# A change to a kernel

A Trainium2 kernel in Tile. Each change is traced through the code before it is run; then its result is given, and at the end why.

## The inputs

From the reference program:

~~~python
kernel_name = 'mk_conv_preact_d4_conv_nchw64_d0df46'
~~~

The reference program's inputs, by name, type and shape:

~~~text
x: float32 [4, 64, 256, 256]
L0_conv_w_in: float32 [384, 64]
L0_conv_w_dw: float32 [384, 1, 3, 3]
L0_conv_fft_filter: float32 [384, 1, 1, 8, 5]
L0_conv_w_out: float32 [64, 192]
L1_conv_kernel: float32 [64, 64, 3, 3]
L2_conv_core: float32 [64, 64, 1, 1]
L2_conv_periphery: float32 [8]
L2_conv_threshold: float32 [1]
L2_conv_scale: float32 [1]
L3_conv_weights1: float32 [64, 64, 16, 16, 2]
L3_conv_weights2: float32 [64, 64, 16, 16, 2]
~~~

## The kernel

This version passes the check below. Parts that the changes do not touch are left out, as marked.

~~~python
from contextlib import ExitStack
from itertools import count
import numpy as np
import concourse.bass as bass
import concourse.tile as tile
from concourse import mybir
from concourse._compat import with_exitstack
F32 = mybir.dt.float32
U32 = mybir.dt.uint32
AF = mybir.ActivationFunctionType
ALU = mybir.AluOpType
PSUM = bass.MemoryType.PSUM
DRAM = bass.MemoryType.DRAM
C = 64
# ... lines 15 to 17 left out
GROUPS = 32
EPS = 1e-5
def _patch_dft():
    p = PATCH
    h, w = np.meshgrid(np.arange(p), np.arange(p), indexing="ij")
    rows, pick = [], []
    for kw in range(p // 2 + 1):
        edge = kw in (0, p // 2)
        for kh in range(p // 2 + 1 if edge else p):
            ang = 2 * np.pi * (kh * h + kw * w) / p
            sel = np.zeros((p, p // 2 + 1))
# ... lines 29 to 31 left out
            rows.append(np.cos(ang).ravel())
            pick.append(sel.ravel())
            if not (edge and kh in (0, p // 2)):
                rows.append(np.sin(ang).ravel())
                pick.append(sel.ravel())
    fwd = np.array(rows)
    inv = np.linalg.inv(fwd)
    pick = np.array(pick)
    twice = lambda m: np.concatenate([m, m], 0)
    return twice(fwd.T), twice(inv.T), twice(pick).T
def _fno_dft(H, W):
    m = MODES
    kh = np.concatenate([np.arange(m), np.arange(-m, 0)])
    kw = np.arange(m)
    ah = 2 * np.pi * np.outer(np.arange(H), kh) / H
    eh = np.stack([np.cos(ah), -np.sin(ah)], -1).reshape(128, H // 128, 4 * m)
    aw = 2 * np.pi * np.outer(np.arange(W), kw) / W
    cw, sw = np.cos(aw), np.sin(aw)
    ew = np.stack([np.concatenate([cw, -sw], 1), np.concatenate([sw, cw], 1)], 1)
    ew = ew.reshape(W // 128, 128, 2, 2 * m)
    ei = np.stack([np.cos(ah), -np.sin(ah)], 0).transpose(2, 0, 1)
    ei = ei.reshape(2, m, 2, H).transpose(2, 1, 0, 3).reshape(2 * m, 2, H)
    ck = np.where(kw == 0, 1.0, 2.0)[:, None] / (H * W)
    iw = np.concatenate([ck * cw.T, -ck * sw.T], 0)
    return eh, ew, ei, np.concatenate([iw] * 4, 0)
def _constants(H, W):
    f_blk, b_blk, pick = _patch_dft()
# ... lines 59 to 64 stand in the diff
    avg32 = (g32[:, None] == g32[None, :]) / np.sum(g32 == 0)
    chan = np.arange(128) % C
# ... lines 67 to 73 stand in the diff
def _layouts(i):
    order = np.r_[0:128, HID : HID + 128, 128:HID, HID + 128 : 2 * HID]
    a = {k: np.asarray(v) for k, v in i.items()}
    out = {
        "x": a["x"],
        "w_in": a["L0_conv_w_in"][order].T,
        "w_dw": a["L0_conv_w_dw"].reshape(2 * HID, 9)[order].reshape(3, 128, 9).transpose(1, 0, 2),
# ... lines 81 to 84 left out
        "peri": np.broadcast_to(a["L2_conv_periphery"], (128, 8)),
        "thr": np.broadcast_to(a["L2_conv_threshold"], (128, 1)),
        "scl": np.broadcast_to(a["L2_conv_scale"], (128, 1)),
        "wf": np.stack([a["L3_conv_weights1"], a["L3_conv_weights2"]])
# ... lines 89 to 91 left out
    return {k: np.ascontiguousarray(v) for k, v in out.items()}
class _Net:
    def __init__(self, ctx, tc, a):
        self.tc, self.nc, self.a = tc, tc.nc, a
        self.B, _, self.H, self.W = a["x"].shape
        nc = self.nc
        cp = self.cp = ctx.enter_context(tc.tile_pool(name="const", bufs=1))
        self.sp = ctx.enter_context(tc.tile_pool(name="stat", bufs=2))
        dp = ctx.enter_context(tc.tile_pool(name="scratch", bufs=1, space=DRAM))
# ... lines 101 to 104 left out
        self.ident = self.load("c_ident")
        self.avg = self.load("c_avg")
        self.avg32, self.sel32 = self.load("c_avg32"), self.load("c_sel32")
        self.slots = ctx.enter_context(tc.tile_pool(name="slot", bufs=2))
# ... lines 109 to 113 left out
    def load(self, name, pool=None):
        src = self.a[name]
        t = (pool or self.cp).tile(list(src.shape), F32, name=f"sb_{name}")
        self.nc.sync.dma_start(t, src)
        return t
    def after(self, dma, ins):
        why = mybir.DependencyInfo(mybir.DependencyClass.Sync, mybir.DependencyReason.DATA)
        self.tc.add_manual_dep(dma.ins, ins.ins.name, why, reason="pace")
    def slot(self, k, name):
        return self.slots.tile([128, 11, self.W + 2], F32, tag=f"y{k}", name=name)
    def next_norms(self):
        for parts in list(self.norms):
            if next(parts, self) is self:
                self.norms.remove(parts)
    def stats_tile(self, name, n):
        return self.sp.tile([128, self.H // 2, 6], F32, tag="bst", name=name)[:, 0:n]
# ... lines 130 to 151 stand in the diff
        nc.gpsimd.tensor_tensor(r, v, self.mhalf, ALU.pow)
        nc.vector.scalar_tensor_tensor(nb, gm, -1.0, r, ALU.mult, ALU.mult)
    def group_norm32_parts(self, n, b, bst):
        nc, sp, avg, sel = self.nc, self.sp, self.avg32, self.sel32
        mv = sp.tile([128, 2, 2], F32, tag="mv2", name=f"mv{n}_{b}")
        for k in range(2):
            nc.vector.bn_aggr(mv[:, k, :], bst[:, k].rearrange("p n s -> p (n s)"))
        yield
        ps = self.small(f"gn{n}_{b}")
        nc.tensor.matmul(ps[:, 0:2], avg, mv[:, :, 0], start=True, stop=True)
        rn = sp.tile([128, 2, 2], F32, tag="rn2", name=f"rn{n}_{b}")
        gm = sp.tile([128, 2], F32, tag="gm2", name=f"gm{n}_{b}")
        nc.vector.tensor_copy(gm, ps[:, 0:2])
        d = sp.tile([128, 2], F32, tag="gd2", name=f"gd{n}_{b}")
        nc.vector.tensor_sub(d, mv[:, :, 0], gm)
        nc.vector.tensor_mul(d, d, d)
        nc.vector.tensor_add(d, d, mv[:, :, 1])
        yield
        ps2 = self.small(f"gv{n}_{b}")
        nc.tensor.matmul(ps2[:, 0:2], avg, d, start=True, stop=True)
        v = sp.tile([128, 2], F32, tag="gv2", name=f"gvs{n}_{b}")
        nc.vector.tensor_scalar(v, ps2[:, 0:2], EPS, None, ALU.add)
        for k in range(2):
            nc.gpsimd.tensor_tensor(rn[:, k, 0:1], v[:, k : k + 1], self.mhalf, ALU.pow)
        nc.vector.scalar_tensor_tensor(rn[:, :, 1], gm, -1.0, rn[:, :, 0], ALU.mult, ALU.mult)
        yield
        ps3 = self.small(f"gr{n}_{b}")
# ... lines 179 to 184 left out
            dst, src, AF.Identity, bias=self.nb[n][p0:p1, b : b + 1], scale=self.r[n][p0:p1, b : b + 1]
        )
    def layer0(self, dst):
        with ExitStack() as ctx:
            self._layer0(ctx, dst)
    def _layer0(self, ctx, dst):
# ... lines 191 to 200 stand in the diff
        Q = 32
# ... lines 202 to 221 stand in the diff
        p_v, p_g, p_h = pool("l0v", 2), pool("l0g", 1), pool("l0h", 2)
        fdft, bdft = self.load("c_fdft", cp), self.load("c_bdft", cp)
        pick, filt = self.load("c_pick", cp), self.load("filt", cp)
        wdw = self.load("w_dw", cp)
        ps = small("psf")
        nc.tensor.matmul(ps[:, :384], pick, filt, start=True, stop=True)
        flt = cp.tile([128, 1, 384], F32, name="flt")
        nc.vector.tensor_copy(flt[:, 0, :], ps[:, :384])
        win = cp.tile([128, 384], F32, name="win")
        for s in range(2):
            nc.sync.dma_start(win[halves[s]], a["w_in"])
        wout = cp.tile([128, 4, C], F32, name="wout")
        for k in range(4):
            nc.sync.dma_start(wout[quarters[k]], a["w_out"][0:128].rearrange("(g q) o -> q g o", q=Q))
        woutc = cp.tile([128, C], F32, name="woutc")
        for s in range(2):
            nc.sync.dma_start(woutc[halves[s]], a["w_out"][128:HID])
        eye = cp.tile([128, Q], F32, name="eye")
        nc.vector.tensor_copy(eye, self.ident[:, 0:Q])
        for k in range(1, 4):
            nc.vector.tensor_add(eye, eye, self.ident[:, k * Q : (k + 1) * Q])
        diag = cp.tile([128, 2, 9, Q], F32, name="diag")
        for t in range(2):
            for k in range(9):
                nc.vector.tensor_scalar(diag[:, t, k, :], eye, wdw[:, t, k : k + 1], None, ALU.mult)
        place = lambda t: divmod(t, NJ)
        exists = lambda t: 0 <= t < NS
        x0, xns, xT, xf, ups, yt, lt, vt, ht, rt, po, bst1, gt = ({} for _ in range(13))
        def load_x(t, *sides, ins=None):
            b, j = place(t)
            if t not in x0:
                x0[t] = p_x.tile([128, 8, HW2], F32, tag="x", name=f"x0_{t}")
            for s in sides:
                d = nc.sync.dma_start(
                    x0[t][halves[s]], a["x"][b, :, 8 * j : 8 * j + 8, s * HW2 : (s + 1) * HW2]
                )
                if ins:
                    self.after(d, ins)
        def rows_of(t):
            b, j = place(t)
            if j > 0:
                return [(b, 8 * j - 2, 0, 4)]
            parts = [(b - 1, H - 2, 0, 1)] if t > 0 else []
            return parts + ([(b, 0, 1, 4)] if t < NS else [])
        def load_r(t, *sides, ins=None):
            if t not in rt:
                rt[t] = p_r.tile([128, 4, 2, HW2], F32, tag="r", name=f"r0_{t}")
            for b, row, lo, hi in rows_of(t):
                for s in sides:
                    d = nc.sync.dma_start(
                        rt[t][halves[s], lo:hi].rearrange("p k r w -> p (k r) w"),
                        a["x"][b, :, row : row + 2 * (hi - lo), s * HW2 : (s + 1) * HW2],
                    )
                    if ins:
                        self.after(d, ins)
        def normalize_x(t):
            if not exists(t):
                return
            xn = xns[t] = p_xn.tile([128, HW2 // 16, 2, 8, 8], F32, tag="xn", name=f"xn_{t}")
            self.normalize(
# ... lines 282 to 297 stand in the diff
                        nc.tensor.matmul(
                            ps[halves[s], n, k], x[halves[n], k, halves[s]], fdft[halves[n]], start=True, stop=True
# ... lines 300 to 315 stand in the diff
                y = self.slot(i, f"y{i}_{t}")
                nc.gpsimd.memset(y[:, :, 0 : W + 2 : W + 1], 0.0)
                if place(t)[1] == 0:
                    nc.gpsimd.memset(y[:, 0:3, 1 : W + 1], 0.0)
                ys.append(y)
        def copy_y(t):
            if place(t)[1] > 0:
                for y, z in zip(yt[t], yt[t - 1]):
                    nc.scalar.copy(y[:, 0:3, 1 : W + 1], z[:, 8:11, 1 : W + 1])
        def last_y(t):
            ls = lt[t] = []
            for i in range(3):
                y = p_l.tile([128, 4, W + 2], F32, tag=f"l{i}", name=f"l{i}_{t}")
                nc.gpsimd.memset(y[:, :, 0 : W + 2 : W + 1], 0.0)
# ... lines 330 to 338 stand in the diff
                        for c in range(2):
                            nc.tensor.matmul(
                                ps[halves[c], n, s, :, k, :],
                                up[halves[n], s, k, i * 128 + c * C : i * 128 + (c + 1) * C],
                                bdft[halves[n]], start=True, stop=True,
                            )
            for s in range(2):
                w0 = 1 + s * HW2 + g * 64
                nc.scalar.copy(
                    yt[t][i][:, 3:11, w0 : w0 + 64].rearrange("p r (k n w) -> p n r k w", k=4, n=2), ps[:, :, s]
                )
        def chunks_of(t):
            return range(1) if t == NS else range(4)
# ... lines 352 to 382 stand in the diff
            return [(0, 2, lt[t][2], 0)] + ([(2, 8, yt[t][2], 2)] if t < NS else [])
        def vector_tap(t, k):
            dy, dx = divmod(k, 3)
            if k == 0:
                vt[t] = p_v.tile([128, 8, W], F32, tag="v", name=f"v_{t}")
            for lo, hi, y, r in spans_of(t):
                v, s = vt[t][:, lo:hi], y[:, r + dy : r + dy + hi - lo, dx : dx + W]
# ... lines 390 to 393 left out
        def vector_gelu(t, m):
            rows = 2 if t == NS else 8
            if t not in vt or 4 * m >= rows:
                return
            r = slice(4 * m, min(4 * m + 4, rows))
            g = gt[m] = p_g.tile([128, 4, W], F32, tag="g", name=f"g_{t}_{m}")[:, 0 : r.stop - r.start]
            nc.scalar.activation(g[halves[1]], vt[t][halves[0], r], AF.Gelu)
        def vector_gate(t, m):
            if m in gt:
# ... lines 403 to 411 stand in the diff
                        j = 2 * m + z
                        if j not in chunks_of(t):
                            continue
                        for s in range(2):
                            nc.tensor.matmul(
                                po[t][m][halves[s], z, 0:W].rearrange("p (r w) -> p r w", r=2), woutc[halves[m]],
                                v[halves[m], 2 * j : 2 * j + 2, s * HW2 : (s + 1) * HW2],
                                start=True, stop=False, tile_position=(m * C, s * C),
                            )
            h = ht[t]
            for g in groups:
                for j in chunks_of(t):
                    for s in range(2):
                        nc.tensor.matmul(
                            po[t][j // 2][halves[s], j % 2, 0:W].rearrange("p (r w) -> p r w", r=2),
                            wout[quarters[j], g, :], h[quarters[j], g, :, s * HW2 : (s + 1) * HW2],
                            start=False, stop=(g == 3), tile_position=(j * Q, s * C),
                        )
        def add_residual(t):
            ps, r = po.pop(t), rt[t]
            for b, row, lo, hi in rows_of(t):
                for m in range(2):
                    k = slice(max(lo, 2 * m), min(hi, 2 * m + 2))
                    if k.start < k.stop:
                        z = slice(k.start - 2 * m, k.stop - 2 * m)
                        rk = r[:, k].rearrange("p k r w -> p k (r w)")
                        nc.vector.tensor_add(rk, rk, ps[m][:, z, 0:W])
        def finish(t):
            r = rt[t]
            for b, row, lo, hi in rows_of(t):
# ... lines 442 to 445 left out
                if row + 2 * (hi - lo) == H:
                    self.norms.append(self.group_norm_parts(1, b, bst1.pop(b)))
        def store(t, *sides, ins=None):
            if t not in rt:
                return
            for b, row, lo, hi in rows_of(t):
                for s in sides:
                    d = nc.gpsimd.dma_start(
                        dst[b][:, row : row + 2 * (hi - lo), s * HW2 : (s + 1) * HW2],
                        rt[t][halves[s], lo:hi].rearrange("p k r w -> p (k r) w"),
                    )
                    if ins:
                        self.after(d, ins)
        def vector_taps(t, *ks):
# ... lines 460 to 470 stand in the diff
                b, j = place(k)
                if k not in st:
                    st[k] = p_st.tile([128, 4, W], F32, tag="st", name=f"st{b}_{j}")
                for s in sides:
# ... lines 475 to 486 stand in the diff
        st, left, bst0s = {}, {}, {}
        ordered = tc.manual_schedule(
            engines={
                mybir.EngineType.PE, mybir.EngineType.DVE, mybir.EngineType.Activation, mybir.EngineType.SP
            }
        )
        with ordered:
            for t in range(3):
# ... lines 495 to 582 stand in the diff
                    done.pop(k, None)
    def layer1(self, src, dst):
        with ExitStack() as ctx:
            self._layer1(ctx, src, dst)
    def _layer1(self, ctx, src, dst):
        tc, nc, a, B, H, W = self.tc, self.nc, self.a, self.B, self.H, self.W
        pool = lambda name, bufs, **k: ctx.enter_context(tc.tile_pool(name=name, bufs=bufs, **k))
        cp, p_t = pool("l1c", 1), pool("l1t", 2)
        p_s, p_o, pp = pool("l1s", 2), pool("l1o", 3), pool("l1p", 1, space=PSUM)
        turn = count()
        def pair(name):
            return pp.tile([128, 2, 512], F32, tag=f"p{next(turn) % 4}", name=name)
        self.small = lambda name: pair(name)[:, 0, :]
        rows2 = lambda t: t.rearrange("p s (r w) -> p s r w", r=2)
        W1 = W + 1
        halves = [slice(0, C), slice(C, 128)]
# ... lines 599 to 603 left out
        xt, ts, ms, sums, outs, bst = {}, {}, {}, {}, {}, {}
        def load(n):
            if n >= NI:
                return
            b, r0 = its[n]
            x = xt[n] = self.slot(n % 2, f"x1_{n}")[:, 0:10, 0:W]
            for s in range(2):
                top = r0 + 8 * s - 1
                i0, i1 = max(0, -top), min(10, H - top)
                nc.sync.dma_start(x[halves[s], i0:i1], src[b][:, top + i0 : top + i1, :])
        for n in range(3):
            load(n)
        wk = cp.tile([128, 3, 3, C], F32, name="wk")
        for s in range(2):
            nc.sync.dma_start(wk[halves[s]], a["k3"])
# ... lines 619 to 639 left out
        def transform(n, *which):
# ... lines 641 to 646 left out
            for i in which:
# ... lines 648 to 654 left out
        def product(n, i):
            m = ms[n, i] = pair(f"m{i}_{n}")
            tiles = [(s, j) for s in range(2) for j in range(2)]
            for dx in range(3):
                for s, j in tiles:
                    nc.tensor.matmul(
                        rows2(m)[halves[j], s], gs[i][halves[s], dx, :],
                        ts[n][halves[s], i, 2 * j : 2 * j + 2, dx : dx + W],
                        start=(dx == 0), stop=(dx == 2 and i in (1, 2)),
                    )
            if i in (0, 3):
                r = 1 if i == 0 else 2
                for s, j in tiles:
                    nc.tensor.matmul(
                        rows2(m)[halves[j], s], self.ident[halves[s], halves[s]],
                        xt[n][halves[s], r + 4 * j : r + 4 * j + 3 : 2], start=False, stop=True,
                    )
        def fetch(n):
            t = sums[n, 1] = p_s.tile([128, 2, 512], F32, tag="s1", name=f"s1_{n}")
            nc.scalar.copy(t, ms.pop((n, 1)))
        def middle(n):
            m1, m2 = sums.pop((n, 1)), ms.pop((n, 2))
# ... lines 677 to 679 left out
        def result(n, i):
# ... lines 681 to 683 left out
            nc.vector.tensor_add(
                outs[n][:, :, r : r + 3 : 2], rows2(ms.pop((n, i))), rows2(sums.pop((n, i)))
            )
        def finish(n):
# ... lines 688 to 690 left out
            if b not in bst:
                bst[b] = self.stats_tile(f"bst2_{b}", H * W // 1024)
            o = outs.pop(n)
            for s in range(2):
                for i in (0, 2):
                    nc.vector.bn_stats(bst[b][:, r0 // 4 + i + s, :], o[:, s, i : i + 2].rearrange("p r w -> p (r w)"))
            v = dst[b][:, r0 : r0 + 16, :].rearrange("c (s j r) w -> j c s r w", s=2, j=2)
            for j in range(2):
                nc.gpsimd.dma_start(v[j], o[halves[j]])
            if r0 + 16 == H:
                self.norms.append(self.group_norm_parts(2, b, bst.pop(b)))
# ... lines 702 to 705 left out
        ):
# ... lines 707 to 709 left out
            for n in range(NI):
                load(n + 3)
# ... lines 712 to 723 left out
                self.next_norms()
                xt.pop(n)
                ts.pop(n)
# ... lines 727 to 730 left out
    def _layer2(self, ctx, src, dst):
        tc, nc, a, B, H, W = self.tc, self.nc, self.a, self.B, self.H, self.W
        pool = lambda name, bufs, **k: ctx.enter_context(tc.tile_pool(name=name, bufs=bufs, **k))
        cp, p_q = pool("l2c", 1), pool("l2q", 5)
        p_z, p_m, p_s, p_r = pool("l2z", 1), pool("l2m", 2), pool("l2s", 4), pool("l2r", 3)
        p_d, pp = pool("l2d", 1), pool("l2p", 1, space=PSUM)
        turn = count()
        def pair(name):
            return pp.tile([128, 2, 512], F32, tag=f"p{next(turn) % 4}", name=name)
        self.small = lambda name: pair(name)[:, 0, :]
        rows2 = lambda t: t.rearrange("p z (r w) -> p z r w", r=2)
        Q = 32
        W1 = W + 1
        halves = [slice(0, C), slice(C, 128)]
        quarters = [slice(k * Q, (k + 1) * Q) for k in range(4)]
        xns = [self.slot(k, f"xn2_{k}_{i}")[:, 0:10] for i, k in enumerate((1, 2, 2))]
# ... lines 747 to 751 left out
        xt, xn, rt, q, masks, sels, po, bst = ({} for _ in range(8))
        def load(n, g, s, ins=None):
            if n >= NI:
                return
            b, r0 = its[n]
            if s == 0:
                xt[n, g] = self.slot(((2 * n + g) % 3) % 2, f"x2_{n}_{g}")[:, 0:10, 0:W]
            top = r0 + 16 * g + 8 * s - 1
            i0, i1 = max(0, -top), min(10, H - top)
            d = nc.sync.dma_start(xt[n, g][halves[s], i0:i1], src[b][:, top + i0 : top + i1, :])
            if ins:
                self.after(d, ins)
        for n, g in ((0, 0), (0, 1), (1, 0)):
            for s in range(2):
                load(n, g, s)
        ones = cp.tile([128, Q], F32, name="ones")
        nc.vector.memset(ones, 1.0)
        peri, thr, scl = self.load("peri", cp), self.load("thr", cp), self.load("scl", cp)
# ... lines 770 to 772 left out
        for s in range(2):
            nc.sync.dma_start(wc[halves[s]], a["core"])
        eye = cp.tile([128, Q], F32, name="eye2")
        nc.vector.tensor_copy(eye, self.ident[:, 0:Q])
        for k in range(1, 4):
            nc.vector.tensor_add(eye, eye, self.ident[:, k * Q : (k + 1) * Q])
# ... lines 779 to 781 left out
        taps = [divmod(k, 3) for k in range(9) if k != 4]
# ... lines 783 to 787 left out
        def load_r(n, h, g, ins=None):
            if n >= NI:
                return
            if g == 0:
                rt[n, h] = p_r.tile([128, 2, 2, 2 * W], F32, tag="r", name=f"r2_{n}_{h}")
            for j in range(4):
                d = nc.sync.dma_start(rt[n, h][quarters[j], g], outer(src, n, h, j)[:, g])
                if ins:
                    self.after(d, ins)
# ... lines 797 to 826 left out
        parts = ((0, 0, 1), (0, 0, 0), (1, 1, 0), (1, 0, 0), (2, 1, 1), (2, 0, 0), (3, 1, 0), (3, 0, 1))
        def divergence(n, g, loads={}):
# ... lines 829 to 831 left out
            for m, (k, r, o) in enumerate(parts):
                for h in range(2):
                    for j in range(4):
                        ins = nc.tensor.matmul(
# ... lines 836 to 866 left out
        def tap(ps, w, n, h, dy, dx, **flags):
            for g in range(2):
                for k in range(2):
                    i = 2 * g + k
                    for j in range(4):
                        ins = nc.tensor.matmul(
                            rows2(ps[g])[quarters[j], k], w[quarters[i]],
                            z[quarters[i], h, 2 * j + dy : 2 * j + dy + 2, dx : dx + W],
                            tile_position=(i * Q, j * Q), **flags,
# ... lines 876 to 883 left out
        def periphery(n, h, loads={}):
            ps = po["o", n, h] = [pair(f"one_{n}_{h}_{g}") for g in range(2)]
            for k, (dy, dx) in enumerate(taps):
                ins = tap(ps, wp[:, k], n, h, dy, dx, start=(k == 0), stop=(k == 7))
# ... lines 888 to 894 left out
        def add_residual(n, h):
            for g in range(2):
                r = rt[n, h][:, g]
                nc.vector.tensor_add(r, r, sels.pop((n, h, g)))
            for j in range(4):
                for g in range(2):
                    nc.gpsimd.dma_start(outer(dst, n, h, j)[:, g], rt[n, h][quarters[j], g])
# ... lines 902 to 967 left out
    def _layer3(self, ctx, src, dst):
        tc, nc, a, B, H, W = self.tc, self.nc, self.a, self.B, self.H, self.W
# ... lines 970 to 972 left out
        CC, NK = 4, 2
        NX, NY = 6, 7
        turn = count()
        def load(b, c0, name, pool=None):
            if pool is None:
                x = self.slot(next(turn) % 3, name).rearrange("p r w -> p (r w)")[:, 0 : CC * NH * W]
                x = x.rearrange("p (c n w) -> p c n w", c=CC, n=NH)
            else:
                x = pool.tile([128, CC, NH, W], F32, tag="x", name=name)
            nc.sync.dma_start(
                x.rearrange("p c n w -> p c (n w)"),
                src[b][c0 : c0 + CC].rearrange("c (p n) w -> p c (n w)", n=NH),
            )
            return x
# ... lines 987 to 994 left out
        halves = [slice(0, C), slice(C, 128)]
        with ExitStack() as c2:
            p_w = pool(c2, "l3w", 3)
            p_ah, p_a = pool(c2, "l3ah", 1), pool(c2, "l3a", 3)
# ... lines 999 to 1001 left out
            self.small = lambda name: ps_m.tile([128, 512], F32, tag="m", name=name)
# ... lines 1003 to 1005 left out
            for b in range(B):
# ... lines 1007 to 1038 left out
                for n in range(NW):
                    for ri in range(2):
                        for g in range(4):
                            nc.tensor.matmul(
# ... lines 1043 to 1045 left out
                                tile_position=(0, 32 * g),
# ... lines 1047 to 1086 left out
        with ExitStack() as c2:
# ... lines 1088 to 1090 left out
            parts = [(B - 1, c0) for c0 in range(C - NX * CC, C, CC)]
# ... lines 1092 to 1104 left out
            for i, (b, c0) in enumerate(parts):
# ... lines 1106 to 1112 left out
                for o0 in range(c0, c0 + CC, 4):
# ... lines 1114 to 1121 left out
                    for o in range(4):
                        q = slice(32 * o, 32 * o + 32)
                        psy = ps_y.tile([128, NH, W], F32, tag="y", name=f"psy3_{b}_{o0}_{o}")
                        for n in range(NH):
                            nc.tensor.matmul(
                                psy[:, n, :], z[q, n], iw[q, :], start=True, stop=True,
                                tile_position=(32 * o, 0),
# ... lines 1129 to 1143 left out
def kernel(**inputs):
    import concourse.bacc as bacc
    from concourse.bass_utils import run_bass_kernel_spmd
    B, _, H, W = inputs["x"].shape
# ... lines 1148 to 1158 left out
~~~

## The check

Each version is built for the chip and then run in the instruction-level simulator with its race detector on. The run must end, and the outputs must be finite and agree with the reference within bounds. A version can fail by a data race, a semaphore race, a deadlock, NaN or inf, wrong values, a read of memory that it has not written, or a refusal by the build. The simulator fills memory that was never written with NaN and refuses most reads of bytes that still belong to an earlier tile. Tile gives a tile its slot at its first write; tiles of one tag take their slots in the order in which the code first writes them, while other ready work may be reordered; a deadlock over slots is found when the kernel is built.

## Change 1, to the kernel above

~~~diff
--- before.py
+++ after.py
@@ -59,6 +59,9 @@
     eh, ew, ei, iw = _fno_dft(H, W)
     grp = (np.arange(128) % C) // (C // GROUPS)
     avg = (grp[:, None] == grp[None, :]) / np.sum(grp == 0)
+    grpp = np.arange(128) // 2 // (C // GROUPS)
+    avgp = (grpp[:, None] == grpp[None, :]) / np.sum(grp == 0)
+    avgx = (grpp[:, None] == grp[None, :]) / np.sum(grp == 0)
     half = np.arange(128) // C
     ones = half[:, None] == half[None, :]
     g32 = (np.arange(128) % 32) // (C // GROUPS)
@@ -67,7 +70,7 @@
     sel32 = np.stack([np.arange(128)[:, None] + 32 * k == chan[None, :] for k in range(2)], 1)
     sel32[32:] = False
     out = {
-        "c_ident": np.eye(128), "c_avg32": avg32, "c_sel32": sel32, "c_fdft": f_blk, "c_bdft": b_blk, "c_pick": pick, "c_avg": avg,
+        "c_ident": np.eye(128), "c_avg32": avg32, "c_sel32": sel32, "c_fdft": f_blk, "c_bdft": b_blk, "c_pick": pick, "c_avg": avg, "c_avgp": avgp, "c_avgx": avgx,
         "c_ones": ones, "c_eh": eh, "c_ew": ew, "c_ei": ei, "c_iw": iw,
     }
     return {k: np.ascontiguousarray(v, dtype=np.float32) for k, v in out.items()}
@@ -130,22 +133,27 @@
     def group_norm(self, *args):
         for _ in self.group_norm_parts(*args):
             pass
-    def group_norm_parts(self, n, b, bst):
+    def group_norm_parts(self, n, b, bst, avg=None):
+        same, moved = avg or (self.avg, self.avg)
         nc, sp = self.nc, self.sp
         mv = sp.tile([128, 2], F32, tag="mv", name=f"mv{n}_{b}")
         nc.vector.bn_aggr(mv, bst.rearrange("p n s -> p (n s)"))
         yield
         ps = self.small(f"gn{n}_{b}")
-        nc.tensor.matmul(ps[:, 0:1], self.avg, mv[:, 0:1], start=True, stop=True)
+        nc.tensor.matmul(ps[:, 0:1], same, mv[:, 0:1], start=True, stop=True)
+        if moved is not same:
+            nc.tensor.matmul(ps[:, 1:2], moved, mv[:, 0:1], start=True, stop=True)
         gm = sp.tile([128, 1], F32, tag="gm", name=f"gm{n}_{b}")
         nc.vector.tensor_copy(gm, ps[:, 0:1])
         d = sp.tile([128, 1], F32, tag="gd", name=f"gd{n}_{b}")
         nc.vector.tensor_sub(d, mv[:, 0:1], gm)
         q = sp.tile([128, 1], F32, tag="gq", name=f"gq{n}_{b}")
         nc.vector.scalar_tensor_tensor(q, d, d, mv[:, 1:2], ALU.mult, ALU.add)
+        if moved is not same:
+            nc.vector.tensor_copy(gm, ps[:, 1:2])
         yield
         ps2 = self.small(f"gv{n}_{b}")
-        nc.tensor.matmul(ps2[:, 0:1], self.avg, q, start=True, stop=True)
+        nc.tensor.matmul(ps2[:, 0:1], moved, q, start=True, stop=True)
         v = sp.tile([128, 1], F32, tag="gv", name=f"gvs{n}_{b}")
         nc.vector.tensor_scalar(v, ps2[:, 0:1], EPS, None, ALU.add)
         r, nb = self.r[n][:, b : b + 1], self.nb[n][:, b : b + 1]
@@ -191,10 +199,9 @@
         tc, nc, a, B, H, W = self.tc, self.nc, self.a, self.B, self.H, self.W
         pool = lambda name, bufs, **k: ctx.enter_context(tc.tile_pool(name=name, bufs=bufs, **k))
         pp = pool("l0p", 1, space=PSUM)
-        turn = count()
-        def pair(name):
-            return pp.tile([128, 2, 512], F32, tag=f"p{next(turn) % 4}", name=name)
-        small = self.small = lambda name: pair(name)[:, 0, :]
+        def pair(tag, name):
+            return pp.tile([128, 2, 512], F32, tag=f"p{tag}", name=name)
+        small = self.small = lambda name: pair(2, name)[:, 0, :]
         HW2 = W // 2
         NJ = H // 8
         NS = B * NJ
@@ -202,20 +209,21 @@
         halves = [slice(0, C), slice(C, 128)]
         quarters = [slice(k * Q, (k + 1) * Q) for k in range(4)]
         src_t = a["x"].rearrange("b c (j s r) w -> b c j s r w", r=4, s=2)
-        def input_stats(t, k, bst):
+        def input_stats(t, k, bst, *which):
             tf = t.rearrange("p r w -> p (r w)")
             n = 4 * W // 512
-            for i in range(n):
+            for i in which or range(n):
                 nc.vector.bn_stats(bst[:, k * n + i, :], tf[:, i * 512 : (i + 1) * 512])
         new_bst0 = lambda b: self.sp.tile([128, NJ * 4 * W // 512, 6], F32, tag="bst0", name=f"bst0_{b}")
-        with tc.tile_pool(name="l0i", bufs=12) as p_i:
+        with tc.tile_pool(name="l0i", bufs=12) as p_i, tc.tile_pool(name="l0a", bufs=1) as p_a:
             bst0 = new_bst0(0)
+            flat = a["x"][0].rearrange("c (s h) w -> (c s) (h w)", s=2)
+            avgs = [self.load(name, p_a) for name in ("c_avgp", "c_avgx")]
             for k in range(NJ):
                 t = p_i.tile([128, 4, W], F32, tag="st", name=f"st_{k}")
-                for s in range(2):
-                    nc.sync.dma_start(t[halves[s]], src_t[0, :, k, s])
+                nc.sync.dma_start(t.rearrange("p r w -> p (r w)"), flat[:, 4 * W * k : 4 * W * (k + 1)])
                 input_stats(t, k, bst0)
-            self.group_norm(0, 0, bst0)
+            self.group_norm(0, 0, bst0, avgs)
         cp = pool("l0c", 1)
         p_st, p_x, p_r, p_xn = pool("l0st", 2), pool("l0x", 2), pool("l0r", 2), pool("l0xn", 1)
         p_T, p_f, p_u, p_l = pool("l0xT", 1), pool("l0xf", 2), pool("l0up", 2), pool("l0l", 1)
@@ -282,16 +290,16 @@
                 xn.rearrange("p k n r w -> p r (k n) w"),
                 x0.pop(t).rearrange("p r (m w) -> p r m w", w=8), 0, place(t)[0],
             )
-        def transpose_x(t):
+        def transpose_x(t, tag):
             xn = xns.pop(t)
-            ps = pair(f"psT_{t}").rearrange("p z (k m) -> p (z k) m", m=128)
+            ps = pair(tag, f"psT_{t}").rearrange("p z (k m) -> p (z k) m", m=128)
             for k in range(8):
                 nc.tensor.transpose(ps[:, k, :], xn[:, k].rearrange("p n r w -> p (n r w)"), self.ident)
             xT[t] = p_T.tile([128, 8, 128], F32, tag="xT", name=f"xT_{t}")
             nc.scalar.copy(xT[t], ps)
-        def transform_x(t):
+        def transform_x(t, tag):
             x = xT.pop(t)
-            ps = pair(f"psF_{t}").rearrange("p n (k m) -> p n k m", m=C)
+            ps = pair(tag, f"psF_{t}").rearrange("p n (k m) -> p n k m", m=C)
             for k in range(8):
                 for n in range(2):
                     for s in range(2):
@@ -300,16 +308,19 @@
                         )
             xf[t] = p_f.tile([128, 2, 8, C], F32, tag="xf", name=f"xf_{t}")
             nc.scalar.copy(xf[t], ps)
-        def expand(t, g, k):
-            if k == 0:
+        def expand(t, g, s, k, tag):
+            if not exists(t):
+                return [], lambda: None
+            if (t, g) not in ups:
                 ups[t, g] = p_u.tile([128, 2, 4, 384], F32, tag="up", name=f"up_{t}_{g}")
-            ps = pair(f"psu_{t}_{g}_{k}")
-            for s in range(2):
-                for n in range(2):
-                    nc.tensor.matmul(
-                        ps[halves[n], s, 0:384], xf[t][halves[s], n, 4 * g + k], win[halves[s]], start=True, stop=True
-                    )
-            nc.vector.tensor_mul(ups[t, g][:, :, k, :], ps[:, :, 0:384], flt.broadcast_to([128, 2, 384]))
+            ps = pair(tag, f"psu_{t}_{g}_{s}_{k}")[:, :, 0:384]
+            def give(n, i):
+                nc.tensor.matmul(
+                    ps[halves[n], i], xf[t][halves[s], n, 4 * g + k + i], win[halves[s]], start=True, stop=True
+                )
+            def filtered():
+                nc.vector.tensor_mul(ups[t, g][:, s, k : k + 2, :], ps, flt.broadcast_to([128, 2, 384]))
+            return [(give, n, i) for i in range(2) for n in range(2)], filtered
         def new_y(t):
             ys = yt[t] = []
             for i in range(3):
@@ -330,9 +341,11 @@
                 nc.gpsimd.memset(y[:, 3, 1 : W + 1], 0.0)
                 nc.scalar.copy(y[:, 0:3, 1 : W + 1], yt[t - 1][i][:, 8:11, 1 : W + 1])
                 ls.append(y)
-        def invert(t, g, i):
+        def invert(t, g, i, tag):
+            if not exists(t):
+                return
             up = ups[t, g]
-            ps = pair(f"psy_{t}_{g}_{i}").rearrange("p n (s r k w) -> p n s r k w", s=2, r=8, k=4)
+            ps = pair(tag, f"psy_{t}_{g}_{i}").rearrange("p n (s r k w) -> p n s r k w", s=2, r=8, k=4)
             for s in range(2):
                 for k in range(4):
                     for n in range(2):
@@ -352,31 +365,33 @@
         def rows_in(t, i, p, j, dy):
             y, r = (lt[t][i], dy) if j == 0 and t in lt else (yt[t][i], 2 * j + dy)
             return y[p, r : r + 2]
-        def depthwise(t, i, *transfers):
-            d = [pair(f"psd_{t}_{i}_{m}").rearrange("p z (r w) -> p z r w", r=2) for m in range(2)]
-            for k in range(9):
+        def bank_pair(t, i, m, tag):
+            return pair(tag, f"psd_{t}_{i}_{m}").rearrange("p z (r w) -> p z r w", r=2)
+        def taps(t, i, d, *parts, fill=()):
+            fill = list(fill)
+            work = [(m, k, q, j) for m, k in parts for q in (2 * m, 2 * m + 1) for j in chunks_of(t)]
+            for n, (m, k, q, j) in enumerate(work):
                 dy, dx = divmod(k, 3)
-                for q in range(4):
-                    for j in chunks_of(t):
-                        ins = nc.tensor.matmul(
-                            d[q // 2][quarters[j], q % 2], diag[quarters[q], i, k, :],
-                            rows_in(t, i, quarters[q], j, dy)[:, :, dx : dx + W],
-                            start=(k == 0), stop=(k == 8), tile_position=(q * Q, j * Q),
-                        )
-                if k % 2 == 0 and k // 2 < len(transfers):
-                    f, *args = transfers[k // 2]
-                    f(*args, ins=ins)
-            return d
-        def gate_part(t, d):
+                ins = nc.tensor.matmul(
+                    d[m][quarters[j], q % 2], diag[quarters[q], i, k, :],
+                    rows_in(t, i, quarters[q], j, dy)[:, :, dx : dx + W],
+                    start=(k == 0), stop=(k == 8), tile_position=(q * Q, j * Q),
+                )
+                if n % 3 == 2 and fill:
+                    f, *args = fill.pop(0)
+                    f(*args)
+            for f, *args in fill:
+                f(*args)
+            return ins
+        def gate_part(t, m, d):
             p = slice(0, Q * len(chunks_of(t)))
-            h = ht[t] = p_h.tile([128, 4, 2, W], F32, tag="h", name=f"h_{t}")
-            for m in range(2):
-                nc.scalar.activation(h[p, 2 * m : 2 * m + 2], d[m][p], AF.Gelu)
-        def value_part(t, d):
+            if m == 0:
+                ht[t] = p_h.tile([128, 4, 2, W], F32, tag="h", name=f"h_{t}")
+            nc.scalar.activation(ht[t][p, 2 * m : 2 * m + 2], d[m][p], AF.Gelu)
+        def value_part(t, m, d):
             p = slice(0, Q * len(chunks_of(t)))
-            for m in range(2):
-                hm = ht[t][p, 2 * m : 2 * m + 2]
-                nc.vector.tensor_mul(hm, hm, d[m][p])
+            hm = ht[t][p, 2 * m : 2 * m + 2]
+            nc.vector.tensor_mul(hm, hm, d[m][p])
         def spans_of(t):
             if t not in lt:
                 return [(0, 8, yt[t][2], 0)]
@@ -403,9 +418,9 @@
                 g = gt.pop(m)
                 r = slice(4 * m, 4 * m + g.shape[1])
                 nc.vector.tensor_mul(vt[t][halves[m], r], g[halves[1]], vt[t][halves[1], r])
-        def project(t, *groups):
+        def project(t, *groups, tags=()):
             if 0 in groups:
-                po[t] = [pair(f"pso_{t}_{m}") for m in range(1 if t == NS else 2)]
+                po[t] = [pair(tags[m], f"pso_{t}_{m}") for m in range(1 if t == NS else 2)]
                 v = vt[t]
                 for z in range(2):
                     for m in range(2):
@@ -460,11 +475,11 @@
             if t in vt or (ks[0] == 0 and 0 <= t <= NS):
                 for k in ks:
                     vector_tap(t, k)
-        AHEAD = 4
+        AHEAD = 6
         def parts_of(t):
             if t < 0:
                 return []
-            more = [NJ + t // 6] if t < 6 * AHEAD and t % 6 == 4 else []
+            more = [NJ + t // 4] if t < 4 * AHEAD and t % 4 == 2 else []
             return [k for k in [NJ + AHEAD + t] + more if k < NS]
         def load_stats(t, *sides, ins=None):
             for k in parts_of(t):
@@ -475,12 +490,12 @@
                     d = nc.sync.dma_start(st[k][halves[s]], src_t[b, :, j, s])
                     if ins:
                         self.after(d, ins)
-        def next_stats(t):
+        def next_stats(t, i):
             for k in parts_of(t):
                 b, j = place(k)
                 if b not in bst0s:
-                    bst0s[b], left[b] = new_bst0(b), NJ
-                input_stats(st.pop(k), j, bst0s[b])
+                    bst0s[b], left[b] = new_bst0(b), 2 * NJ
+                input_stats(st[k] if i == 0 else st.pop(k), j, bst0s[b], i)
                 left[b] -= 1
                 if left[b] == 0:
                     self.norms.append(self.group_norm_parts(0, b, bst0s.pop(b)))
@@ -495,88 +510,115 @@
                 load_x(t, 0, 1)
             for t in range(2):
                 normalize_x(t)
-                transpose_x(t)
-                transform_x(t)
-            for k in range(4):
-                expand(0, 0, k)
+                transpose_x(t, 0)
+                transform_x(t, 1)
+            normalize_x(2)
             new_y(0)
-            for k in range(4):
-                expand(0, 1, k)
-                if k < 3:
-                    invert(0, 0, k)
-            for k in range(4):
-                expand(1, 0, k)
-                if k < 3:
-                    invert(0, 1, k)
+            for t, g in ((0, 0), (0, 1), (1, 0)):
+                for s in range(2):
+                    for k in (0, 2):
+                        products, filtered = expand(t, g, s, k, k // 2)
+                        for f, *args in products:
+                            f(*args)
+                        filtered()
+                if t == 0:
+                    for i in range(3):
+                        invert(0, g, i, 2 + i % 2)
+            transpose_x(2, 0)
             vector_taps(0, 0)
             for t in range(NS + 2):
+                B2, C2, X, Y = 2, 3, t % 2, 1 - t % 2
+                vector_taps(t - 1, 8)
                 if exists(t + 1):
                     new_y(t + 1)
                 vector_gelu(t - 1, 0)
-                normalize_x(t + 2)
+                vector_gelu(t - 1, 1)
                 vector_taps(t, 1)
+                u = [expand(t + 1, 1, 1, 0, C2), expand(t + 1, 1, 1, 2, Y)]
+                if t <= NS:
+                    d = {0: bank_pair(t, 0, 0, B2)}
+                    ins = taps(t, 0, d, (0, 0), (0, 1), (0, 2), fill=u[0][0] + u[1][0])
+                    load_r(t, 0, ins=ins)
+                u[0][1]()
+                u[1][1]()
                 vector_gate(t - 1, 0)
-                vector_gelu(t - 1, 1)
+                vector_gate(t - 1, 1)
                 vector_taps(t, 2)
-                vector_gate(t - 1, 1)
-                vector_taps(t, 3, 4)
                 if t <= NS:
-                    loads = [(load_r, t, 0), (load_r, t, 1)]
-                    if exists(t + 3):
-                        loads += [(load_x, t + 3, 0), (load_x, t + 3, 1)]
-                    gate_part(t, depthwise(t, 0, *loads))
-                next_stats(t - 1)
-                self.next_norms()
+                    d[1] = bank_pair(t, 0, 1, X)
+                    for k in range(6):
+                        ins = taps(t, 0, d, (0, k + 3), (1, k))
+                        if k == 1:
+                            load_r(t, 1, ins=ins)
+                        if k in (3, 5) and exists(t + 3):
+                            load_x(t + 3, k // 4, ins=ins)
+                    gate_part(t, 0, d)
+                u = [expand(t + 1, 1, 0, 0, C2), expand(t + 1, 1, 0, 2, Y)]
+                if t <= NS:
+                    taps(t, 0, d, (1, 6), (1, 7), (1, 8), fill=u[0][0] + u[1][0])
+                    gate_part(t, 1, d)
+                u[0][1]()
+                u[1][1]()
+                vector_taps(t, 3)
+                next_stats(t - 1, 0)
+                invert(t + 1, 0, 0, B2)
+                if t - 1 in rt:
+                    project(t - 1, 0, tags=(C2, X))
                 if exists(t + 2):
-                    transpose_x(t + 2)
-                if exists(t + 1):
-                    invert(t + 1, 0, 0)
-                if t - 1 in rt:
-                    project(t - 1, 0)
-                if exists(t + 2):
-                    transform_x(t + 2)
+                    transform_x(t + 2, Y)
                 if t - 1 in rt:
                     project(t - 1, 1, 2, 3)
+                    add_residual(t - 1)
+                self.next_norms()
+                invert(t + 1, 0, 1, B2)
+                vector_taps(t, 4)
+                if exists(t + 1):
+                    copy_y(t + 1)
+                u = [expand(t + 2, 0, 1, 0, C2), expand(t + 2, 0, 1, 2, X)]
+                if t + 1 == NS or place(t + 1)[1] == 0:
+                    last_y(t + 1)
+                if t <= NS:
+                    d = {0: bank_pair(t, 1, 0, Y)}
+                    ins = taps(t, 1, d, (0, 0), (0, 1), (0, 2), fill=u[0][0] + u[1][0])
+                    store(t - 1, 0, ins=ins)
+                else:
+                    store(t - 1, 0, 1)
+                u[0][1]()
+                u[1][1]()
                 vector_taps(t, 5)
                 if t - 1 in rt:
-                    add_residual(t - 1)
-                if exists(t + 1):
-                    invert(t + 1, 0, 1)
-                    expand(t + 1, 1, 0)
-                    expand(t + 1, 1, 1)
-                    invert(t + 1, 0, 2)
-                    expand(t + 1, 1, 2)
-                    expand(t + 1, 1, 3)
-                if t - 1 in rt:
                     finish(t - 1)
-                self.next_norms()
-                if exists(t + 1):
-                    copy_y(t + 1)
+                next_stats(t - 1, 1)
                 vector_taps(t, 6, 7)
                 if t <= NS:
-                    moves = [(store, t - 1, 0), (store, t - 1, 1), (load_stats, t, 0), (load_stats, t, 1)]
-                    d = depthwise(t, 1, *moves)
-                    vector_taps(t, 8)
-                    value_part(t, d)
-                else:
-                    store(t - 1, 0, 1)
-                self.next_norms()
-                if t + 1 == NS or place(t + 1)[1] == 0:
-                    last_y(t + 1)
-                if exists(t + 1):
-                    invert(t + 1, 1, 2)
-                if exists(t + 2):
-                    expand(t + 2, 0, 0)
-                    expand(t + 2, 0, 1)
-                if exists(t + 1):
-                    invert(t + 1, 1, 0)
-                vector_taps(t + 1, 0)
-                if exists(t + 2):
-                    expand(t + 2, 0, 2)
-                    expand(t + 2, 0, 3)
-                if exists(t + 1):
-                    invert(t + 1, 1, 1)
-                self.next_norms()
+                    d[1] = bank_pair(t, 1, 1, B2)
+                for k in range(6):
+                    if t <= NS:
+                        ins = taps(t, 1, d, (0, k + 3), (1, k))
+                    if k == 0:
+                        invert(t + 1, 0, 2, C2)
+                    if k == 1 and t <= NS:
+                        store(t - 1, 1, ins=ins)
+                    if k == 2:
+                        invert(t + 1, 1, 2, X)
+                        vector_taps(t + 1, 0)
+                    if k in (3, 5) and t <= NS:
+                        load_stats(t, k // 4, ins=ins)
+                    if k == 4:
+                        invert(t + 1, 1, 0, C2)
+                normalize_x(t + 3)
+                if t <= NS:
+                    value_part(t, 0, d)
+                u = [expand(t + 2, 0, 0, 0, X), expand(t + 2, 0, 0, 2, C2)]
+                if t <= NS:
+                    taps(t, 1, d, (1, 6), (1, 7), (1, 8), fill=u[0][0] + u[1][0])
+                u[0][1]()
+                if t <= NS:
+                    value_part(t, 1, d)
+                u[1][1]()
+                invert(t + 1, 1, 1, Y)
+                if exists(t + 3):
+                    transpose_x(t + 3, X)
                 for g in range(2):
                     ups.pop((t + 1, g), None)
                 for done, k in ((vt, t - 1), (ht, t - 1), (rt, t - 1), (yt, t - 1), (lt, t - 1)):
~~~

### Trace

1. The hunks, in order.
   - Constants: `avgp`, `avgx`, both [128,128], are added as `c_avgp`, `c_avgx`.
   - `group_norm_parts`: optional pair `same, moved`; a second matmul into column 1 of `ps`; `gm` is rewritten.
   - `pair(tag, name)`: PSUM tags p0..p3 are named explicitly, and `small` always takes p2.
   - First statistics: batch 0 is loaded as `flat[:, 4*W*k : 4*W*(k+1)]`, with a new pool `l0a`.
   - `transpose_x`, `transform_x`, `invert` take a tag. `expand(t, g, s, k, tag)` handles one `s` and two `k`, and returns its matmuls and a DVE closure.
   - `depthwise` becomes `bank_pair` and `taps` with `fill`; `gate_part` and `value_part` work per `m`.
   - `project` takes tags; `AHEAD` is 6; statistics are taken in two halves.
   - The main loop is reordered under the manual schedule of PE, DVE, Activation and SP.

2. Sizes. `transpose_x` walks 8 blocks of `xn`, whose axis is `HW2 // 16`, so HW2 = 128 and W = 256. One pair tile is 2 x 512 fp32, two banks. Four tags with `pp = pool("l0p", 1, space=PSUM)` are eight banks, all of PSUM; each tag has a single slot.

3. Does the flat view pair with the new averages? Partition p = 2c + s, so its channel is p // 2 and its group is `p // 2 // (C // GROUPS)`, which is `grpp`. Both `grp` and `grpp` have four members per group, so the divisor `np.sum(grp == 0)` is right. The matmul gives lhsT.T @ rhs, so `avgx[k, m] = (grpp[k] == grp[m])` moves statistics from the flat layout to the (half, channel) layout. Each partition holds half the image, NJ chunks of 4*W, and the 64 entries of `bst0` are all written.

4. Does the second `start=True` matmul into `ps[:, 1:2]` spoil column 0? The Trainium skill's PSUM page says that the first matmul of a group clears bits and not data over its bank, and neither column accumulates further. Column 0 keeps its value. `d` is formed with the first `gm`, and the later `tensor_copy(gm, ps[:, 1:2])` follows `tensor_sub` in DVE order with a tracked dependency. Closed by `nc.vector.tensor_sub(d, mv[:, 0:1], gm)`.

5. `self.load(name, p_a)` loads two tiles of 512 bytes in a bufs=1 pool. They are named `sb_c_avgp` and `sb_c_avgx`; `self.cp`, also bufs=1, holds several long-lived tiles through the same line, so the name separates them. The lines that pass constants into `a` are left out.

6. Gelu slot. `vector_gelu(t - 1, 0)` and `vector_gelu(t - 1, 1)` now run back to back, while `p_g` is `pool("l0g", 1)`. Is this a cycle? The second gelu on Activation waits for the first `g` to be read by `vector_gate(t - 1, 0)` on DVE. In front of that gate DVE has tap 8 of t-1, tap 1 of t and two filter multiplies. Those need PE matmuls into p3 and pY, whose earlier readers come before the gelus. DVE does not need Activation past the second gelu, so the gate runs and frees the slot. This costs a stall only.

7. Tap 8 moved to the next iteration: does `new_y(t + 1)` overwrite `yt[t - 1][2]` too early? `vector_taps(t - 1, 8)` stands before `new_y(t + 1)`, so the new tile in tag y2 waits for that read. Both gelus also follow tap 8.

8. `ups`, tag "up", has `p_u = pool("l0up", 2)`, unchanged. Before the loop the tiles (0,0), (0,1), (1,0) are first written. (1,0) needs (0,0) free, and all three `invert(0, 0, i)` calls precede it. That part works.

9. Iteration t = 0: X = 0, Y = 1, B2 = 2, C2 = 3. `expand(1, 1, 1, 0, C2)` makes `ups[1, 1]`; its first write is `u[0][1]()`. The slot of (0,1) is free after the three pre-loop inverts with g = 1. The two slots now hold (1,0) and (1,1).

10. Readers of (1,0) in iteration 0: `invert(t + 1, 0, 0, B2)`, `invert(t + 1, 0, 1, B2)`, and the third, `invert(t + 1, 0, 2, C2)`, under `if k == 0:` in the second depthwise loop. Readers of (1,1) come later still, at k = 2, k = 4 and the tail.

11. Between the second and third reader stands `u = [expand(t + 2, 0, 1, 0, C2), expand(t + 2, 0, 1, 2, X)]`. Tile 2 exists, so `ups[2, 0]` is a third tile of the tag. Its first write is the DVE multiply in `u[0][1]()`: `nc.vector.tensor_mul(ups[t, g][:, s, k : k + 2, :], ps, ...)`. Can it get a slot? (1,0) still awaits the matmuls of `invert(1, 0, 2, C2)`, and (1,1) awaits all of its inverts. Neither can be released before those PE instructions.

12. Can PE reach and run `invert(1, 0, 2, C2)` first? Its output is `pair(3, "psy_1_0_2")`. The previous tile of tag p3 is `psu_2_0_1_0`, written by the fill matmuls of `taps(t, 1, d, (0, 0), (0, 1), (0, 2), fill=...)` and read by the very multiply of step 11. With one slot in p3, the invert waits for that multiply.

13. The circle: the multiply waits for a slot of "up"; a slot needs `invert(1, 0, 2)` complete; that invert waits for p3; p3 waits for the multiply. Reordering cannot break it: tiles of tag p3 are first written in code order, and PE and DVE are ordered by `tc.manual_schedule`. The old code called `invert(t + 1, 0, 2)` before `expand(t + 2, 0, 0)`, so its third tile found a slot.

14. Could the late invert use a different tile, or is `ups[2, 0]` older? `if (t, g) not in ups` creates it fresh at t + 2 = 2, and only `(0,*)` and `(1,0)` were expanded before the loop. `ups.pop` at the end of an iteration affects only the dictionary. The circle stands.

15. Remaining places. `xf` has two slots; `transform_x(t + 2, Y)` follows every expand of t, so it is sound. `vt[t + 1]` is first written after `project(t - 1, 0)`, which leaves two live tiles. A psu tile now takes one `s`, so its matmuls share row half `halves[s]`, with column halves `halves[n]`; no two row tiles write one bank there. `vector_taps(t + 1, 0)` follows both inverts of i = 2. No earlier fault appears.

16. Weighing: the statistics layout, norm and gelu slot close. The circle over "up" and p3 is met in the first loop iteration on every schedule, before any value can be computed. Slot deadlocks are found when the kernel is built, so the forecast is a deadlock reported there.

Verdict before the run: it deadlocks (chance of passing: 4 in 100).

### Result

The version deadlocked.

~~~text
DeadlockException: Deadlock detected!
Tile y1_2_1394 (needed by I-1395, InstMemset from kernel.py::328) is waiting for a slot of tag 'y1' of pool 'slot' (bufs=2); all of that tag's slots are held by y1_0_455, y1_1_761.
Tile y2_2_1396 (needed by I-1397, InstMemset from kernel.py::328) is waiting for a slot of tag 'y2' of pool 'slot' (bufs=2); all of that tag's slots are held by y2_0_458, y2_1_763.
Tile l0_64_44694 (needed by I-44695, InstMemset from kernel.py::340) is waiting for a slot of tag 'l0' of pool 'l0l' (bufs=1); all of that tag's slots are held by l0_32_22522.
Tile l1_64_44698 (needed by I-44699, InstMemset from kernel.py::340) is waiting for a slot of tag 'l1' of pool 'l0l' (bufs=1); all of that tag's slots are held by l1_32_22526.
Tile l2_64_44702 (needed by I-44703, InstMemset from kernel.py::340) is waiting for a slot of tag 'l2' of pool 'l0l' (bufs=1); all of that tag's slots are held by l2_32_22530.
Tile y0_3_2084 (needed by I-2085, InstMemset from kernel.py::328) is waiting for a slot of tag 'y0' of pool 'slot' (bufs=2); all of that tag's slots are held by y0_1_759, y0_2_1392.
Tile up_2_0_1057 (needed by I-1093, InstTensorTensor from kernel.py::322) is waiting for a slot of tag 'up' of pool 'l0up' (bufs=2); all of that tag's slots are held by up_1_0_721, up_1_1_766.
Tile psy_1_0_2_1115 (needed by I-1116, InstMatmult from kernel.py::353) is waiting for a slot of tag 'p3' of pool 'l0p' (bufs=1); all of that tag's slots are held by psu_2_0_1_0_1058.
If the tiles on a line above must be live at the same time, raise bufs= for their tag or give some of them another tag.
  line 1197, in kernel: with tile.TileContext(nc) as tc:
~~~

## Trying a fix

Steps 11 to 13 found this circle. `up_2_0_1057` waits on `up_1_0_721` and `up_1_1_766`, while `psy_1_0_2_1115` waits in p3 on `psu_2_0_1_0_1058`. The y and l lines are later waiters. Repair must put the last reader of `ups[t + 1, 0]` before the third `up` tile.

~~~diff
--- before.py
+++ after.py
@@ -575,4 +575,5 @@
                 if exists(t + 1):
                     copy_y(t + 1)
+                invert(t + 1, 0, 2, C2)
                 u = [expand(t + 2, 0, 1, 0, C2), expand(t + 2, 0, 1, 2, X)]
                 if t + 1 == NS or place(t + 1)[1] == 0:
@@ -596,6 +597,4 @@
                     if t <= NS:
                         ins = taps(t, 1, d, (0, k + 3), (1, k))
-                    if k == 0:
-                        invert(t + 1, 0, 2, C2)
                     if k == 1 and t <= NS:
                         store(t - 1, 1, ins=ins)
~~~

In p3 the order becomes projection, inverse, filter product: `add_residual` frees the first and an Activation copy the second. The inverse then releases `up_1_0` before `up_2_0` is written, so two slots suffice and no SBUF or PSUM is added. The other tag sequences, the batch 1 norm deadline at tile 32 and the statistics slots recount cleanly. A second fault hidden by this deadlock, or one in left-out lines, is the remaining risk. Chance of passing: 85 in 100.

The patched version passed the check.

The pass confirms that the third inverse before the third `up` tile breaks the circle, with `bufs=2` kept; no second fault showed. It cures the fault. The change keeps its fills, tags and split statistics, but gives up placing that inverse among the second depthwise taps: the p3 fill matmuls now wait for its Activation copy. The forecast's projection in p3 is absent at t = 0. The word "must" in front of the diff is too strong: the message also names a larger `bufs=` and another tag, and neither was tried here. The patched version was not run on a chip.

## Why change 1 failed

The rule, from the message and the stated slot behaviour: a tile gets its slot at its first write, and a held slot is freed only after the last access of its tile, here that of its last reader. So that reader must not itself wait for the write that needs the slot. Before the change, `invert(t + 1, 0, 2)` preceded `expand(t + 2, 0, 0)`, which kept the two apart. For the check, the patch cures the fault by restoring that order.

On a chip. The build stops while the instructions are being ordered, so no program exists and nothing reaches a chip.

The trace in hindsight. Steps 11 to 13 decided it and hold. In step 3, "the 64 entries" needs NJ = 32, which that step does not derive; the message's `l0_32` and `l0_64` agree with it, since `last_y` runs where a batch starts. Step 5 rests on left-out lines for the constants in `a`. The first run settles the circle only, since it stopped in the build. The patched version ran with the layout, norm and gelu lines unchanged and passed, which agrees with those steps but tests none of them alone.

To carry over. When a software-pipelined loop is reordered, list for each tag the tiles live at every first write, and check that the last reader of the tile whose slot the write needs does not wait for that write, whether through the order of an engine, through data or through the slot of another tag. Here the wait went through the single slot of p3.
